# Cross-attention block followed by a top-two mixture-of-experts feed-forward layer

A Trainium2 kernel in raw Bass, and a series of changes to it. Each change is traced through the code, then its result is given.

The kernel first runs cross-attention with a residual over 16 tiles of 128 tokens, normalises the rows, computes gate logits, and picks two experts per token. It then works through `NF` = 40 expert tiles: GPSIMD gathers rows, the tensor engine multiplies them by the expert's weights in `up` and `down`, and GPSIMD scatters the weighted results into `acc` with an accumulating DMA. Operands are split into fp16 high and low parts, the high part mostly by the scalar engine and the low part mostly by the vector engine, and for the expert tiles `SP` turns both with DMA transposes into `ht` and, from tile 1 on, `xt`. Buffers such as `sg`, `hs`, `ht`, `xt` and `yb` have two slots chosen by `t % 2`. Each engine runs its own instruction stream, and explicit semaphore counts order the hand-overs of buffers and PSUM banks between engines.

## The inputs

The reference program's inputs, by name, type and shape:

~~~text
x: float32 [2, 1024, 256]
ctx_1024: float32 [2, 77, 256]
mask_BxSxS2_bk1: bool [2, 1024, 77]
L0_xattn_Wq: float32 [256, 1024]
L0_xattn_Wk: float32 [256, 1024]
L0_xattn_Wv: float32 [256, 1024]
L0_xattn_Wo: float32 [1024, 256]
L0_xattn_bo: float32 [256]
L0_ffn_w1: float32 [8, 704, 256]
L0_ffn_w2: float32 [8, 256, 704]
L0_ffn_w3: float32 [8, 704, 256]
L0_ffn_new_w1: float32 [1, 704, 256]
L0_ffn_new_w2: float32 [1, 256, 704]
L0_ffn_new_w3: float32 [1, 704, 256]
L0_ffn_gate_weight: float32 [8, 256]
L0_ffn_new_gate_weight: float32 [1, 256]
L0_ffn_gate_bias: float32 [1]
~~~

## The kernel

This version passes the check below. Parts that the changes do not touch are left out, as marked.

~~~python
from contextlib import ExitStack
import itertools
import numpy as np
import concourse.bass as bass
from concourse import mybir
F32, F16, BF16 = mybir.dt.float32, mybir.dt.float16, mybir.dt.bfloat16
I32, U32, U8 = mybir.dt.int32, mybir.dt.uint32, mybir.dt.uint8
ALU = mybir.AluOpType
ACT = mybir.ActivationFunctionType
AX = mybir.AxisListType
P = 128
B, N, D = 2, 1024, 256
T = B * N
J = 77
HEADS, DH = 16, 64
INNER = HEADS * DH
HJ = HEADS * J
HJP = 1280
NCH = HJP // P
PAIRS = HEADS // 2
PJ = 2 * J
KD = D // P
E9 = 9
HID = 704
HC = 6
HB = 2 * HID // P
HCUT = HID // P * P
NT = T // P
TPB = NT // B
NF = (2 * T - E9) // P + E9
TR = T + 2 * P
W13C = KD * 2 * HID
WC = W13C + HC * D
EARLY = 7
SLOTS = 3
# ... lines 36 to 38 left out
FAR = 65536.0
QC = WC // 4
SC_H = [6, 6, 4]
LN_EPS = 1e-5
SP_P, SP_B, SP_W = 1024.0, 64.0, 64.0
MASKED = -3.0e38
Z_ONE = 16.635532
C_ID, C_TRI, C_IOTA, C_LT, C_TOK, C_P = 0, 128, 256, 384, 465, 481
C_ALL = 483
def at_least(eng, sem, n):
    if n > 0:
        eng.wait_ge(sem, n)
def build(nc, x, ctxT, mask, wq, wk, wv, wo, bo, wt, gate, gbias, consts, out):
    with ExitStack() as ctx:
        def sb(name, shape, dt):
            return ctx.enter_context(nc.sbuf_tensor(name, shape, dt))
        def sem(name):
            return ctx.enter_context(nc.semaphore(name))
        def sems(name, n):
            return [sem(f"{name}{k}") for k in range(n)]
        acc = out
        xn2_rows = nc.dram_tensor("xn2_rows", [TR, D], F32, kind="Internal").ap()
# ... lines 61 to 80 left out
        WORK = 37328
        work = sb("work", [P, WORK], mybir.dt.uint8)
        ps = ctx.enter_context(nc.psum_tensor("ps", [P, 8, 512], F32))
# ... lines 84 to 90 left out
        LATE = EARLY * 2 * WC
# ... lines 92 to 124 left out
        ROUTE = o
        xbuf, o = view(work, o, [2, D], F32)
        xnb, o = view(work, o, [2, D], F32)
        ROUTE_MID = o
        ebuf0, o = view(work, o, [HJP], F32)
        ROUTE_END = o
# ... lines 131 to 185 left out
        R = {}
# ... lines 187 to 192 left out
            ("cwv", [2, NT], F32), ("sl", [2, NT], F32), ("sli", [2, NT], I32), ("pi", [2, NT], I32), ("ti", [2, NT], I32),
            ("pf", [2, NT], F16), ("tf", [2, NT], F16), ("val", [2, 2, NT], F16), ("pad", [NF2], F32), ("cws", [NF2], F32),
            ("ef", [NF2], F32), ("u1", [2, K1, 3, NF1], F16),
        ]:
            if name == "sel":
                assert o <= ROUTE_MID, (o, ROUTE_MID)
            if name == "slot":
                R["ecmp"], _ = view(work, o, [NF2, E9], F32)
            if name == "u1":
                R["ueq2"], o2 = view(work, o, [2, NT, NF2], F16)
            R[name], o = view(work, o, shape, dt)
            o = (o + 3) // 4 * 4
        assert max(o, o2) <= ROUTE_END, (o, o2, ROUTE_END)
        con_in, bc_in, ctx_in, mask_in = (sem(n) for n in ("con_in", "bc_in", "ctx_in", "mask_in"))
        wk_in, wq_in, wv_in = sems("wk_in", 2), sems("wq_in", 4), sems("wv_in", 2)
        wo_in, xall_in, half_mm = sems("wo_in", 2), sems("xall_in", 3), sem("half_mm")
        setup = sem("setup")
        cpy = sem("cpy")
        mask_ok = sem("mask_ok")
        stats1, stat1_ok, rstd1 = sem("stats1"), sem("stat1_ok"), sem("rstd1")
        vz_ok, kv_mm, k_ok = (sem(n) for n in ("vz_ok", "kv_mm", "k_ok"))
        v_half = sems("v_half", 2)
        a_mm, a_hi_ok, a_lo_ok = sem("a_mm"), sem("a_hi_ok"), sem("a_lo_ok")
        b_mm, b_hi_ok, b_lo_ok = sem("b_mm"), sem("b_hi_ok"), sem("b_lo_ok")
        w_in = sems("w_in", SLOTS)
        w_sc_ok, w_hi_ok, w_lo_ok = sem("w_sc_ok"), sem("w_hi_ok"), sem("w_lo_ok")
        x_in, xr_in = sems("x_in", 2), sems("xr_in", 2)
        x1_out, xn2_out, xn2_late = sems("x1_out", 2), sems("xn2_out", 2), sems("xn2_late", 2)
        xn_ok, xt_mm, xh_ok, xl_ok, sc_mm = (sem(n) for n in ("xn_ok", "xt_mm", "xh_ok", "xl_ok", "sc_mm"))
        max_ok, sub_ok, exp_ok, sum_ok, rec_ok, norm_ok = (sem(n) for n in (
            "max_ok", "sub_ok", "exp_ok", "sum_ok", "rec_ok", "norm_ok"))
        pt_mm, ph_ok, pl_ok, out_mm, xb_ok, x1_ok = (sem(n) for n in ("pt_mm", "ph_ok", "pl_ok", "out_mm", "xb_ok", "x1_ok"))
        st_ok, mv_ok, ve_ok, rstd_ok, xn2_ok = (sem(n) for n in ("st_ok", "mv_ok", "ve_ok", "rstd_ok", "xn2_ok"))
        xn2t_mm, xn2t_ok, gate_mm, lg_ok = (sem(n) for n in ("xn2t_mm", "xn2t_ok", "gate_mm", "lg_ok"))
        rt = sem("rt")
        cut_ok, max8_ok = sem("cut_ok"), sem("max8_ok")
        x0_mm, x0h_ok, x0l_ok = sem("x0_mm"), sem("x0h_ok"), sem("x0l_ok")
        s16_ok, rank_mm, top_ok, sig_ok, v1_ok, u1_ok, v2_ok, map_mm, idx_ok, eid_ok, tab_ok, held_ok = (sem(n) for n in (
            "s16_ok", "rank_mm", "top_ok", "sig_ok", "v1_ok", "u1_ok", "v2_ok", "map_mm", "idx_ok", "eid_ok", "tab_ok", "held_ok"))
        zero_ok, zero_out, clear = sem("zero_ok"), sem("zero_out"), sem("clear")
        g_in, s_out = sems("g_in", 2), sems("s_out", 2)
        fxh_ok, fxl_ok, w13_mm, silu_ok, h_ok = (sem(n) for n in (
            "fxh_ok", "fxl_ok", "w13_mm", "silu_ok", "h_ok"))
        hh_ok, hl_ok, w2_mm, y_ok = (sem(n) for n in ("hh_ok", "hl_ok", "w2_mm", "y_ok"))
        xt_in, ht_in = sems("xt_in", 2), sems("ht_in", 2)
        xv = x.rearrange("(i p) d -> i p d", p=P)
        LAG_OUT, LAG_X1, LAG_XN2, LAG_G = 2, 3, 4, 5
        W_STEP = 2
        W_PRE = 4
        WARM, WARM_IDS, WARM_OUT = 40, 30, 16
        def on(s, lag):
            return 0 <= s - lag < NT
        def cap(n):
            return min(n, NT)
        F_FIRST, F_LAST = -3, NF + 5
        Y_BANKS = (7, 4)
        def onf(s, lag):
            return 0 <= s - lag < NF
        def turned(eng, t):
            n = t // 2 + (t % 2)
            if t >= 0 and n > 0:
                eng.wait_ge(xt_in[t % 2], 16 * n)
        W_LAST = W_STEP + 2 * EARLY - W_PRE // 2
        def on_w(n):
            return W_STEP <= n < W_LAST
        def w_at(n):
            return W_PRE + 2 * (n - W_STEP)
        def w_place(c):
            if c < W_PRE:
                return 4 * EARLY - W_PRE + c
            return (c - W_PRE + 4) % (4 * EARLY - 4) if c < 4 * EARLY else c
        def w_chunk(c, plane):
            q = w_place(c)
            off = (q // 4) * 2 * WC + plane * WC + (q % 4) * QC
            return w_all[:, off:off + QC]
# ... lines 268 to 274 left out
        def head_col(h):
            return (h % 2 * PAIRS + h // 2) * J
        def chunk_heads(c, r):
            base = r * PAIRS * J
            lo, hi = max(c * P - base, 0), min((c + 1) * P - base, PAIRS * J)
            return range(lo // J, (hi - 1) // J + 1) if lo < hi else range(0)
        def b_bank(k):
            return ps[:, B_BANKS[k], :].rearrange("p (b d) -> p b d", b=B)
        K_BANKS, A_BANKS, V_BANKS = (4, 5, 6, 7), (0, 1, 2, 3), (4, 5, 6)
        B_CHUNKS, B_BANKS = (0, 5, 1, 6, 2, 8, 3, 7, 4, 9), (3, 4, 5, 6, 3, 4, 3, 4, 5, 6)
        RANK_BANK, ID_BANK, CW_BANK, X0_BANK = (0, 5), (1, 6), 5, 4
        WARM_BANK, WARM_LATE = 5, 2
        X_CUTS = (0, 2, 4, NT)
        S_CUTS = (0, 2, 4, 8, 12, NT)
        def rank_of(ph):
            n = (K1 if ph == 0 else NT) + 1
            return ps[:, RANK_BANK[ph], 0:n * E9].rearrange("p (i e) -> p i e", e=E9)
        def map_of(ph):
            if ph == 0:
                return [ps[:, ID_BANK[0], 0:NF1]] + [ps[:, CW_BANK, v * NF1:(v + 1) * NF1] for v in range(2)]
            return [ps[:, ID_BANK[1], v * NF2:(v + 1) * NF2] for v in range(3)]
        block = ctx.enter_context(nc.Block())
        @block.sync
        def _(sp):
# ... lines 299 to 304 left out
            def load_x_all(g):
                i0, i1 = X_CUTS[g], X_CUTS[g + 1]
                sp.dma_start(x_all[:, i0:i1], x_tiles[:, i0:i1]).then_inc(xall_in[g], 16)
            def load_wv(g):
                sp.dma_start(wv_sb[:, :, g * half:(g + 1) * half],
                             wv[:, g * half:(g + 1) * half].rearrange("(k p) n -> p k n", p=P)).then_inc(wv_in[g], 16)
            for g in range(4):
# ... lines 312 to 315 left out
                if g == 1:
                    sp.dma_start(con[:], consts).then_inc(con_in, 16)
                    load_wv(0)
            load_wv(1)
            sp.dma_start(mask32, mask).then_inc(mask_in, 16)
            load_x_all(1)
            for g in range(2):
                sp.dma_start(wo_sb[:, 4 * g:4 * g + 4],
                             wo[g * half:(g + 1) * half].rearrange("(m p) n -> p m n", p=P)).then_inc(wo_in[g], 16)
            def load_w(c):
                at_least(sp, w_lo_ok, c - SLOTS + 1)
                q = w_place(c)
                sp.dma_start(stage[:, c % SLOTS, :], wt[q // 4, :, q % 4 * QC:(q % 4 + 1) * QC]).then_inc(w_in[c % SLOTS], 16)
# ... lines 329 to 339 left out
            def load_x(i):
                at_least(sp, xn_ok, i - 1)
                sp.dma_start(xbuf[:, i % 2], xv[i]).then_inc(x_in[i % 2], 16)
            def load_xr(i):
                at_least(sp, x1_ok, i - 1)
                sp.dma_start(xrb[:, i % 2], xv[i]).then_inc(xr_in[i % 2], 16)
            def store_x1(i):
                sp.wait_ge(x1_ok, i + 1)
                sp.dma_start(acc[i * P:(i + 1) * P, :], x1b[:, i % 2]).then_inc(x1_out[i % 2], 16)
            def store_xn2(i):
                sp.wait_ge(xn2_ok, i + 1)
                landed = xn2_out[i % 2] if i < K1 else xn2_late[i % 2]
                sp.dma_start(xn2_rows[i * P:(i + 1) * P, :], xn2b[:, i % 2]).then_inc(landed, 16)
# ... lines 353 to 366 left out
                if n == W_LAST:
                    load_w(4 * EARLY)
                    load_w(4 * EARLY + 1)
                if n == W_LAST + 1:
                    load_w(4 * EARLY + 2)
            for n in range(NT + 1):
                step(n)
            store_x1(NT - 3)
            store_xn2(NT - 4)
            store_x1(NT - 2)
            store_xn2(NT - 3)
            load_w(4 * EARLY + 3)
            store_x1(NT - 1)
            store_xn2(NT - 2)
            def turn_hidden(t):
                at_least(sp, w2_mm, t - 1)
                sp.wait_ge(hl_ok, t + 1)
                sp.dma_start_transpose(out=ht[:, t % 2], in_=hs[:, t % 2]).then_inc(ht_in[t % 2], 16)
            def turn_tokens(t):
                at_least(sp, w13_mm, 4 * (t - 1))
                sp.wait_ge(fxl_ok, t)
                sp.dma_start_transpose(out=xt[:, t % 2], in_=xs[:, t % 2]).then_inc(xt_in[t % 2], 16)
            def fstep(n):
                if n == -1:
                    sp.wait_ge(out_mm, NT)
                if n == 1:
                    sp.wait_ge(x1_ok, NT)
                    for k in range(2):
                        sp.wait_ge(x1_out[k], 16 * NT // 2)
                if onf(n, 1):
                    turn_hidden(n - 1)
                if onf(n, -2) and n > -2:
                    turn_tokens(n + 2)
                if n == -1:
                    store_xn2(NT - 1)
                    load_w(4 * E9 - 4)
                    load_w(4 * E9 - 3)
                if n == 0:
                    load_w(4 * E9 - 2)
                if n == 3:
                    load_w(4 * E9 - 1)
            for n in range(F_FIRST, F_LAST):
                fstep(n)
            for k in range(2):
                sp.wait_ge(s_out[k], 16 * (NF // 2))
        @block.tensor
        def _(pe):
            def head_values(w, m, bank):
                for k in range(KD):
                    mm = pe.matmul(ps[:, bank, 0:B * J], w[:, k, m * P:(m + 1) * P], ctx_sb[:, k, :],
                                   start=(k == 0), stop=(k == KD - 1))
                mm.then_inc(kv_mm, 1)
            def key_side(m):
                pe.wait_ge(k_ok, PAIRS if m >= 2 else m + 1)
                pe.wait_ge(wq_in[m // 2], 16)
                at_least(pe, a_lo_ok, 2 * m - 2)
# ... lines 423 to 430 left out
            def value_side(m):
                pe.wait_ge(wv_in[m // (PAIRS // 2)], 16)
                for r in range(2):
                    at_least(pe, v_half[r], m - 2)
                head_values(wv_sb, m, V_BANKS[m % 3])
            def b_terms(k, r):
                return [(k, r, b, m) for b in range(B) for m in chunk_heads(B_CHUNKS[k], r)]
            def b_product(k, r, b, m, start=False, stop=False):
                rows, cols = slice(r * DH, (r + 1) * DH), slice(B_CHUNKS[k] * P, (B_CHUNKS[k] + 1) * P)
                return pe.matmul(b_bank(k)[:, b], vz[rows, m % 3, b, cols], wo_sb[rows, m, :], start=start, stop=stop,
                                 skip_group_check=True)
            def make_b(g):
                at_least(pe, b_lo_ok, (0, 0, 2, 6, 6)[g])
                for half in range(2):
                    pe.wait_ge(wo_in[half], 16)
                    pe.wait_ge(v_half[half], PAIRS)
                even, odd = b_terms(2 * g, 0), b_terms(2 * g + 1, 1)
                rest = b_terms(2 * g, 1)
                assert len(even) == len(odd)
                for i in range(len(even)):
                    end = i == len(even) - 1
                    mm = b_product(*even[i], start=(i == 0), stop=(end and not rest))
                    if end:
                        mm.then_inc(half_mm if rest else b_mm, 1)
                    mm = b_product(*odd[i], start=(i == 0), stop=end)
                    if end:
                        mm.then_inc(b_mm, 1)
                if rest:
                    pe.wait_ge(half_mm, 1)
                    for i in range(len(rest)):
                        mm = b_product(*rest[i], stop=(i == len(rest) - 1))
                    mm.then_inc(b_mm, 1)
            def warm(n, bank):
                for _ in range(n):
                    pe.matmul(ps[:, bank, 0:P], onesb[:], onesb[:], start=True, stop=True)
# ... lines 466 to 557 left out
            def second_map():
                for q in range(2 * NT):
                    pe.wait_ge(v2_ok, q // 8 + 1)
                    hot = vhot2a[:, q, :] if q < V2 else vhot2b[:, q - V2, :]
                    mm = pe.matmul(ps[:, ID_BANK[1], 0:3 * NF2], hot, u2[:, q // NT, q % NT].rearrange("p v t -> p (v t)"),
                                   start=(q == 0), stop=(q == 2 * NT - 1))
                mm.then_inc(map_mm, 1)
# ... lines 565 to 634 left out
            drain()
            def weights(off, n):
                return w_all[:, bass.ds(off, n)]
            def up(t, wbase, after_gates):
                if t == 0:
                    pe.wait_ge(x0l_ok, 1)
# ... lines 641 to 643 left out
                for c in range(4):
                    if c < 2:
                        at_least(pe, silu_ok, 2 * t + (c - 1))
                    else:
                        at_least(pe, h_ok, 2 * t + (c - 3))
                    for k in range(KD):
                        for n, (block, pl) in enumerate(((k, 0), (KD + k, 0), (k, 1))):
                            off = pl * WC + k * 2 * HID + c * half
                            mm = pe.matmul(ps[:, c, 0:half], xt[:, t % 2, block, :], weights(wbase + off, half),
                                           start=(k == 0 and n == 0), stop=(k == KD - 1 and n == 2))
                    mm.then_inc(w13_mm, 1)
                    if c == 1:
                        after_gates()
            def down(t, wbase):
                at_least(pe, y_ok, t - 1)
                pe.wait_ge(ht_in[t % 2], (t // 2) * 16 + 16)
                for c in range(HC):
                    terms = ((c, 0), (HC + c, 0), (c, 1)) if c < HC - 1 else ((c, 0), (c, 1))
                    for n, (block, pl) in enumerate(terms):
                        mm = pe.matmul(ps[:, Y_BANKS[t % 2], 0:D], ht[:, t % 2, block, :],
                                       weights(wbase + (pl * WC + W13C + c * D), D),
                                       start=(c == 0 and n == 0), stop=(c == HC - 1 and n == 1))
                mm.then_inc(w2_mm, 1)
            def expert(t):
                pe.wait_ge(eid_ok, 1 if t < NF1 else 2)
                return pe.value_load(eid[0:1, t:t + 1], min_val=0, max_val=E9 - 1)
            eids = {0: expert(0)}
            def next_expert(t):
                if t < NF:
                    eids[t] = expert(t)
            pe.wait_ge(w_lo_ok, 4 * EARLY)
            for s in range(NF + 2):
                if s < NF:
                    if s < 8:
                        pe.wait_ge(w_lo_ok, eids[s] * 4 + 4)
                    elif s == 8:
                        pe.wait_ge(w_lo_ok, 4 * E9)
                    up(s, eids[s] * (2 * WC), lambda: next_expert(s + 1))
                if s == 0:
                    gate_turn(NT - 1)
                    gate_logits(NT - 1)
                if s == 2:
                    pe.wait_ge(lg_ok, NT)
                    first_weights()
                if s == 3:
                    ranks(1)
                if s == 10:
                    second_map()
                if s >= 2:
                    down(s - 2, eids.pop(s - 2) * (2 * WC))
        @block.scalar
        def _(act):
            def a_high(h):
                act.wait_ge(a_mm, h + 1)
                act.activation(a_hi[:, :, :, head_col(h):head_col(h) + J],
                               ps[:, A_BANKS[h % 4], 0:KD * B * J].rearrange("p (k b j) -> p k b j", k=KD, b=B),
                               ACT.Copy).then_inc(a_hi_ok, 1)
            def v_even(m):
                rows, j0 = slice(0, DH), head_col(2 * m)
                act.wait_ge(kv_mm, PAIRS + m + 1)
                act.activation(vz[rows, m % 3, :, j0:j0 + J],
                               ps[rows, V_BANKS[m % 3], 0:B * J].rearrange("p (b j) -> p b j", b=B),
                               ACT.Copy).then_inc(v_half[0], 1)
            for m in range(PAIRS):
                act.wait_ge(kv_mm, m + 1)
                act.activation(kt[:, m, :], ps[:, K_BANKS[m % 4], 0:B * J], ACT.Copy).then_inc(k_ok, 1)
            def b_high(g):
                act.wait_ge(b_mm, 2 * g + 2)
                for k in (2 * g, 2 * g + 1):
                    act.activation(b_hi[:, :, B_CHUNKS[k], :], b_bank(k), ACT.Copy, scale=SP_B).then_inc(b_hi_ok, 1)
            def normalise(i):
                at_least(act, x_in[i % 2], (i // 2) * 16)
# ... lines 716 to 720 left out
            def w_high(c):
                act.wait_ge(w_in[c % SLOTS], c // SLOTS * 16 + 16)
                act.activation(stage[:, c % SLOTS, :], stage[:, c % SLOTS, :], ACT.Copy, scale=SP_W).then_inc(w_sc_ok, 1)
                act.wait_ge(w_sc_ok, c + 1)
                act.activation(w_chunk(c, 0), stage[:, c % SLOTS, :], ACT.Copy).then_inc(w_hi_ok, 1)
            def w_direct(c):
                act.wait_ge(w_in[c % SLOTS], c // SLOTS * 16 + 16)
                act.activation(w_chunk(c, 0), stage[:, c % SLOTS, :], ACT.Copy, scale=SP_W).then_inc(w_hi_ok, 1)
            def x_high(i):
                act.wait_ge(xt_mm, i + 1)
                at_least(act, sc_mm, 3 * (i - 1))
                act.activation(x_h[:, i % 2], ps[:, 7, 0:D].rearrange("p (k t) -> p k t", k=KD), ACT.Copy).then_inc(xh_ok, 1)
            def exp(i):
                act.wait_ge(sub_ok, 3 * i + 3)
                act.activation(ebuf[i % 2][:, 0:HJ], ebuf[i % 2][:, 0:HJ], ACT.Exp, scale=DH ** -0.5).then_inc(exp_ok, 1)
            def p_high(i):
                at_least(act, out_mm, i)
                for g, (c0, c1) in enumerate(((0, 4), (4, 8), (8, 10))):
                    act.wait_ge(pt_mm, 3 * i + g + 1)
                    act.activation(pt_h[:, c0:c1, :], ps[:, 3 + g, 0:(c1 - c0) * P].rearrange("p (c t) -> p c t", t=P),
                                   ACT.Copy, scale=SP_P).then_inc(ph_ok, 1)
            def gate_copy(i):
                act.wait_ge(xn2t_mm, i + 1)
                at_least(act, gate_mm, i)
                act.activation(xn2t, ps[:, 7, 0:D].rearrange("p (k t) -> p k t", k=KD), ACT.Copy).then_inc(xn2t_ok, 1)
            def sigmoids():
                act.wait_ge(top_ok, NT)
                act.activation(R["sgm"], top_val[:, 0:2 * NT].rearrange("p (i k) -> p k i", k=2), ACT.Sigmoid).then_inc(sig_ok, 1)
            def step(n):
# ... lines 750 to 774 left out
                if n == W_STEP + (4 * EARLY - 4 - W_PRE) // 2:
                    act.wait_ge(stat1_ok, len(S_CUTS) - 1)
                if n == NT - 1:
                    gate_copy(n - LAG_G)
# ... lines 779 to 789 left out
            def first_high():
                act.wait_ge(x0_mm, 1)
                act.activation(xt[:, 0, 0:KD, :], ps[:, X0_BANK, 0:D].rearrange("p (k t) -> p k t", k=KD),
                               ACT.Copy).then_inc(x0h_ok, 1)
            def key_pair(m):
                a_high(2 * m)
                a_high(2 * m + 1)
# ... lines 797 to 821 left out
            w_direct(4 * EARLY + 2)
            def fx_high(t):
                turned(act, t - 2)
                act.wait_ge(g_in[t % 2], (t // 2) * 16 + 16)
                act.activation(xs[:, t % 2, 0:D], xg[:, t % 2], ACT.Copy).then_inc(fxh_ok, 1)
            def silu(t):
                at_least(act, hl_ok, t - 1)
                for c in range(2):
                    act.wait_ge(w13_mm, 4 * t + c + 1)
                    act.activation(sg[:, t % 2, c * HID // 2:(c + 1) * HID // 2], ps[:, c, 0:HID // 2], ACT.Silu,
                                   scale=1.0 / SP_W).then_inc(silu_ok, 1)
            def h_high(t):
                at_least(act, ht_in[t % 2], (t // 2) * 16)
                act.wait_ge(h_ok, 2 * t + 2)
                act.activation(hs[:, t % 2, 0:HID], sg[:, t % 2], ACT.Copy).then_inc(hh_ok, 1)
            def weigh(t):
                act.wait_ge(w2_mm, t + 1)
                at_least(act, s_out[t % 2], (t // 2) * 16)
                act.activation(yb[:, t % 2], ps[:, Y_BANKS[t % 2], 0:D], ACT.Copy, scale=cw_all[:, t:t + 1]).then_inc(y_ok, 1)
            def fstep(n):
                if onf(n, 1):
                    h_high(n - 1)
                if onf(n, -2) and n > -2:
                    fx_high(n + 2)
                if n == -1:
                    gate_copy(NT - 2)
                    w_direct(4 * EARLY + 3)
                    act.wait_ge(out_mm, NT)
                if n == 4:
                    w_direct(4 * E9 - 1)
                if n == 1:
                    sigmoids()
                if onf(n, 0):
                    silu(n)
                if n == 0:
                    gate_copy(NT - 1)
                if n == 3:
                    act.wait_ge(tab_ok, 1)
                    for k in range(2):
                        act.wait_ge(x1_out[k], 16 * NT // 2)
                    stored(act, NT - 2)
                    stored(act, NT - 1)
                if n == NF1 + 3:
                    act.wait_ge(tab_ok, 2)
                if onf(n, 3):
                    weigh(n - 3)
                if n == 2:
                    act.wait_ge(map_mm, 2)
                    w_direct(4 * E9 - 4)
                    w_direct(4 * E9 - 3)
                if n == 3:
                    w_direct(4 * E9 - 2)
# ... lines 874 to 876 left out
        def _(dve):
# ... lines 878 to 883 left out
            def v_odd(m):
                rows, j0 = slice(DH, P), head_col(2 * m + 1)
                dve.wait_ge(kv_mm, PAIRS + m + 1)
                dve.tensor_copy(vz[rows, m % 3, :, j0:j0 + J],
                                ps[rows, V_BANKS[m % 3], 0:B * J].rearrange("p (b j) -> p b j", b=B)).then_inc(v_half[1], 1)
            def b_low(g):
                for k in (2 * g, 2 * g + 1):
                    c = B_CHUNKS[k]
                    dve.wait_ge(b_hi_ok, k + 1)
                    dve.scalar_tensor_tensor(out=b_lo[:, :, c, :], in0=b_bank(k), scalar=SP_B, in1=b_hi[:, :, c, :],
                                             op0=ALU.mult, op1=ALU.subtract).then_inc(b_lo_ok, 1)
            def stats1_of(i0, i1):
                for i in range(i0, i1):
                    dve.bn_stats(st_all[:, i % 4], x_all[:, i, :]).then_inc(stats1, 1)
# ... lines 898 to 902 left out
            def a_low(m):
                for h in (2 * m, 2 * m + 1):
                    dve.wait_ge(a_hi_ok, h + 1)
                    src = ps[:, A_BANKS[h % 4], 0:KD * B * J].rearrange("p (k b j) -> p k b j", k=KD, b=B)
                    cols = slice(head_col(h), head_col(h) + J)
                    dve.tensor_tensor(a_lo[:, :, :, cols], src, a_hi[:, :, :, cols], ALU.subtract).then_inc(a_lo_ok, 1)
            dve.wait_ge(xall_in[0], 16)
            stats1_of(0, 2)
            aggregate1(0)
            def x_low(i):
                dve.wait_ge(xh_ok, i + 1)
                dve.tensor_tensor(x_l[:, i % 2], ps[:, 7, 0:D].rearrange("p (k t) -> p k t", k=KD), x_h[:, i % 2],
                                  ALU.subtract).then_inc(xl_ok, 1)
            def score_banks():
                h0 = 0
# ... lines 918 to 920 left out
            def maxima(i):
                for c, (h0, nh, src) in enumerate(score_banks()):
                    dve.wait_ge(sc_mm, 3 * i + (c + 1))
                    dve.tensor_reduce(mx[:, i % 2, h0:h0 + nh], src, AX.X, ALU.max).then_inc(max_ok, 1)
            def shift(i):
                at_least(dve, pt_mm, 3 * (i - 1))
                for c, (h0, nh, src) in enumerate(score_banks()):
                    dve.wait_ge(max_ok, 3 * i + (c + 1))
                    dve.tensor_tensor(ebuf[i % 2][:, h0 * J:(h0 + nh) * J].rearrange("p (h j) -> p h j", j=J), src,
                                      mx[:, i % 2, h0:h0 + nh].unsqueeze(2).to_broadcast([P, nh, J]),
                                      ALU.subtract).then_inc(sub_ok, 1)
            def sums(i):
                dve.wait_ge(exp_ok, i + 1)
# ... lines 934 to 938 left out
            def p_low(i):
                for g, (c0, c1) in enumerate(((0, 4), (4, 8), (8, 10))):
                    dve.wait_ge(ph_ok, 3 * i + g + 1)
                    dve.scalar_tensor_tensor(out=pt_l[:, c0:c1, :],
                                             in0=ps[:, 3 + g, 0:(c1 - c0) * P].rearrange("p (c t) -> p c t", t=P),
                                             scalar=SP_P, in1=pt_h[:, c0:c1, :], op0=ALU.mult,
                                             op1=ALU.subtract).then_inc(pl_ok, 1)
            def residual(i):
                dve.wait_ge(out_mm, i + 1)
# ... lines 948 to 952 left out
            def stats(i):
                dve.wait_ge(x1_ok, i + 1)
                dve.bn_stats(st6[:, i % 2], x1b[:, i % 2]).then_inc(st_ok, 1)
# ... lines 956 to 966 left out
            def logits(i):
                dve.wait_ge(gate_mm, i + 1)
                dve.tensor_tensor(lg[:, i, :], ps[:, 7, D:D + E9], gb_b[:], ALU.add).then_inc(lg_ok, 1)
            def pick(i):
                val, idx = top_val[:, 2 * i:2 * i + 8], top_idx[:, 2 * i:2 * i + 8]
                dve.wait_ge(lg_ok, i + 1)
                dve.tensor_scalar(lg[:, i, :], lg[:, i, :], Z_ONE, None, ALU.min).then_inc(cut_ok, 1)
                dve.wait_ge(cut_ok, i + 1)
                at_least(dve, top_ok, i)
# ... lines 976 to 978 left out
            def w_rest(c):
                dve.wait_ge(w_lo_ok, c)
                dve.wait_ge(w_hi_ok, c + 1)
                dve.scalar_tensor_tensor(out=w_chunk(c, 1), in0=stage[:, c % SLOTS, :], scalar=SP_W, in1=w_chunk(c, 0),
                                         op0=ALU.mult, op1=ALU.subtract).then_inc(w_lo_ok, 1)
            count = [0]
            def link(ins):
                count[0] += 1
                ins.then_inc(rt, 1)
                dve.wait_ge(rt, count[0])
            r = R
            lt = con[:, C_LT:C_LT + E9 * E9].rearrange("p (a b) -> p a b", b=E9)
            def by_expert(a, n):
                return a.unsqueeze(1).to_broadcast([P, n, E9])
            def experts_of(ph):
# ... lines 994 to 996 left out
                idx = top_idx[:, 0:2 * NT].rearrange("p (i k) -> p k i", k=2)[:, :, lo:hi]
                dve.wait_ge(top_ok, hi)
                for k in range(2):
                    ins = dve.tensor_tensor(oh[:, k], by_expert(con[:, C_IOTA:C_IOTA + E9], n),
                                            idx[:, k].unsqueeze(2).to_broadcast([P, n, E9]), ALU.is_equal)
                link(ins)
                dve.tensor_tensor(s16[:, 0:hi, :], r["oh"][:, 0, 0:hi], r["oh"][:, 1, 0:hi], ALU.add).then_inc(s16_ok, 1)
            def tiles_of(total):
                link(total)
# ... lines 1006 to 1021 left out
            def tile_hot(out, n, nf):
                return dve.tensor_tensor(out, r["tf"][:, :, 0:n].unsqueeze(3).to_broadcast([P, 2, n, nf]),
                                         iota16[:, 0:nf].unsqueeze(1).unsqueeze(1).to_broadcast([P, 2, n, nf]), ALU.is_equal)
            def tile_value(out, hot, v, n, nf):
                val = r["val"][:, v - 1, :, 0:n] if v else con[:, C_TOK:C_TOK + n].unsqueeze(1).to_broadcast([P, 2, n])
                return dve.tensor_tensor(out, hot, val.unsqueeze(3).to_broadcast([P, 2, n, nf]), ALU.mult)
            def row_hot(out, pf, n):
                return dve.tensor_tensor(out, iota16[:].unsqueeze(1).to_broadcast([P, n, P]),
                                         pf.unsqueeze(2).to_broadcast([P, n, P]), ALU.is_equal)
# ... lines 1031 to 1046 left out
            def rows_of(ph):
                lo, n = (0, NF1) if ph == 0 else (NF1, NF2)
                tab = map_of(ph)
                dve.wait_ge(map_mm, 1 if ph == 0 else 3)
                for odd in range(2):
                    ins = dve.tensor_scalar(r["pad"][:, odd:n:2], tab[0][:, odd:n:2], 0.0, con[:, C_P + odd:C_P + odd + 1],
# ... lines 1053 to 1058 left out
                link(dve.tensor_reduce(r["ef"][:, 0:n], r["ecmp"][:, 0:n], AX.X, ALU.add))
                dve.tensor_scalar(eid[:, lo:lo + n], r["ef"][:, 0:n], float(E9 - 1), None, ALU.min).then_inc(eid_ok, 1)
            def held_of(ph):
                lo, n = (0, NF1) if ph == 0 else (NF1, NF2)
                dve.wait_ge(eid_ok, ph + 1)
                link(dve.tensor_tensor(r["ef"][:, 0:n - 1], eid[:, lo + 1:lo + n], eid[:, lo:lo + n - 1], ALU.not_equal))
                dve.tensor_scalar(held[:, lo + 1:lo + n], r["ef"][:, 0:n - 1], 16.0, None, ALU.mult).then_inc(held_ok, 1)
            def shares():
                v1, v2 = r["val"][:, 0], r["val"][:, 1]
# ... lines 1068 to 1074 left out
            def tile_weights(ph):
                lo, n = (0, NF1) if ph == 0 else (NF1, NF2)
                tab = map_of(ph)
                dve.wait_ge(map_mm, 2 if ph == 0 else 3)
                link(dve.tensor_copy(r["cws"][:, 0:n], tab[1]))
                link(dve.tensor_tensor(r["cws"][:, 0:n], tab[2], r["cws"][:, 0:n], ALU.add))
                dve.tensor_scalar(cw_all[:, lo:lo + n], r["cws"][:, 0:n], 1.0 / SP_W, None, ALU.mult).then_inc(tab_ok, 1)
            def second_counts():
                rank = rank_of(1)
# ... lines 1084 to 1096 left out
            def second_rows(g):
                hot = vhot2a[:, 8 * g:8 * g + 8, :] if 8 * g < V2 else vhot2b[:, 8 * g - V2:8 * g + 8 - V2, :]
                pf = r["pf"].rearrange("p k i -> p (k i)")[:, 8 * g:8 * g + 8]
                row_hot(hot, pf, 8).then_inc(v2_ok, 1)
            def step(n):
                if on(n, 1):
                    sums(n - 1)
                if n == 1:
                    b_low(1)
                    b_low(2)
                    dve.wait_ge(xall_in[2], 16)
                    stats1_of(4, 6)
                if n == 2:
# ... lines 1110 to 1143 left out
            def first_low():
                dve.wait_ge(x0h_ok, 1)
                dve.tensor_tensor(xt[:, 0, KD:2 * KD, :], ps[:, X0_BANK, 0:D].rearrange("p (k t) -> p k t", k=KD),
                                  xt[:, 0, 0:KD, :], ALU.subtract).then_inc(x0l_ok, 1)
            def drain():
                dve.wait_ge(xt_mm, NT)
# ... lines 1150 to 1190 left out
            for m in (6, 7):
                v_odd(m)
            dve.wait_ge(xall_in[1], 16)
            stats1_of(2, 4)
            aggregate1(1)
# ... lines 1196 to 1198 left out
            def first_shares():
                shares()
                link(tile_value(r["u1"][:, :, :, 1, :], ueq1, 1, K1, NF1))
                tile_value(r["u1"][:, :, :, 2, :], ueq1, 2, K1, NF1).then_inc(u1_ok, 1)
            def fx_low(t):
                dve.wait_ge(fxh_ok, t)
                dve.tensor_tensor(xs[:, t % 2, D:2 * D], xg[:, t % 2], xs[:, t % 2, 0:D], ALU.subtract).then_inc(fxl_ok, 1)
            def hidden(t):
                for c in range(2):
                    cols = slice(c * HID // 2, (c + 1) * HID // 2)
                    dve.wait_ge(silu_ok, 2 * t + c + 1)
                    dve.wait_ge(w13_mm, 4 * t + c + 3)
                    dve.scalar_tensor_tensor(out=sg[:, t % 2, cols], in0=ps[:, 2 + c, 0:HID // 2], scalar=1.0 / SP_W,
                                             in1=sg[:, t % 2, cols], op0=ALU.mult, op1=ALU.mult).then_inc(h_ok, 1)
            def h_low(t):
                dve.wait_ge(hh_ok, t + 1)
                dve.tensor_tensor(hs[:, t % 2, HID:HC * P], sg[:, t % 2, HCUT:HID], hs[:, t % 2, HCUT:HID], ALU.subtract)
                dve.tensor_tensor(hs[:, t % 2, HC * P:HB * P], sg[:, t % 2, 0:HCUT], hs[:, t % 2, 0:HCUT],
                                  ALU.subtract).then_inc(hl_ok, 1)
            def fstep(n):
                if onf(n, 1):
                    h_low(n - 1)
                if n == 3:
                    tile_weights(0)
                if onf(n, -2) and n > -2:
                    fx_low(n + 2)
                if n == -1:
                    w_rest(4 * EARLY + 2)
                    normalise2(NT - 1)
                    logits(NT - 2)
                    pick(NT - 2)
                    w_rest(4 * EARLY + 3)
                if n == 4:
                    w_rest(4 * E9 - 1)
                if onf(n, 0):
                    hidden(n)
                if n == 0:
                    logits(NT - 1)
                    pick(NT - 1)
                    experts_of(1)
                if n == 1:
                    first_shares()
                if n == 2:
                    w_rest(4 * E9 - 4)
                    w_rest(4 * E9 - 3)
                if n == 3:
                    w_rest(4 * E9 - 2)
                    second_counts()
                if n == 4:
                    second_slots()
                if n == 5:
                    link(tile_hot(r["ueq2"], NT, NF2))
                    tile_value(u2[:, :, :, 0, :], r["ueq2"], 0, NT, NF2)
                if n == 6:
                    for v in range(1, 3):
                        tile_value(u2[:, :, :, v, :], r["ueq2"], v, NT, NF2)
                if n == 7:
                    for k in range(2):
                        dve.wait_ge(x1_out[k], 16 * NT // 2)
                    stored(dve, NT - 2)
                    stored(dve, NT - 1)
                if n in (7, 8):
                    for g in range(2):
                        second_rows(2 * (n - 7) + g)
                if n == 10:
                    rows_of(1)
                if n == 11:
                    tile_weights(1)
                    held_of(1)
# ... lines 1268 to 1270 left out
        def _(pool):
            def rstd_first(g):
                i = slice(*S_CUTS[g:g + 2])
                pool.wait_ge(stat1_ok, g + 1)
                pool.tensor_scalar(rstd_all[:, i], mv_all[:, i, 1], LN_EPS, None, ALU.add).then_inc(rstd1, 1)
                pool.tensor_scalar(nmr_all[:, i], mv_all[:, i, 0], -1.0, None, ALU.mult).then_inc(rstd1, 1)
                pool.wait_ge(rstd1, 4 * g + 2)
                pool.tensor_tensor(rstd_all[:, i], rstd_all[:, i], mhalf[:, i], ALU.pow).then_inc(rstd1, 1)
# ... lines 1279 to 1283 left out
            pool.tensor_copy(trib[:], con[:, C_TRI:C_TRI + P])
            pool.tensor_copy(iota16[:], con[:, C_IOTA:C_IOTA + P]).then_inc(setup, 1)
            pool.wait_ge(cpy, 1)
            rstd_first(0)
            pool.wait_ge(mask_in, 16)
            pool.tensor_scalar(maskb, mask8, MASKED, None, ALU.mult).then_inc(mask_ok, 1)
            rstd_first(1)
            def w_low(c):
                pool.wait_ge(w_hi_ok, c + 1)
                pool.tensor_tensor(w_chunk(c, 1), stage[:, c % SLOTS, :], w_chunk(c, 0), ALU.subtract).then_inc(w_lo_ok, 1)
            def norm(i):
                pool.wait_ge(rec_ok, i + 1)
                e3 = ebuf[i % 2][:, 0:HJ].rearrange("p (h j) -> p h j", j=J)
                pool.tensor_tensor(e3, e3, rr[:, i % 2].unsqueeze(2).to_broadcast([P, HEADS, J]), ALU.mult).then_inc(norm_ok, 1)
            def bias(i):
                pool.wait_ge(xr_in[i % 2], (i // 2) * 16 + 16)
                pool.tensor_tensor(xrb[:, i % 2], xrb[:, i % 2], bo_b[:], ALU.add).then_inc(xb_ok, 1)
# ... lines 1301 to 1335 left out
            def gather(t):
                at_least(pool, g_in[t % 2], (t // 2) * 16)
                if t == 2:
                    pool.wait_ge(x0_mm, 1)
                at_least(pool, fxl_ok, t - 2)
                pool.indirect_dma_start(out=xg[:, t % 2], out_offset=None, in_=xn2_rows[0:K1 * P, :] if t < NF1 else xn2_rows,
                                        in_offset=bass.IndirectOffsetOnAxis(ap=idx_all[:, t:t + 1], axis=0)
                                        ).then_inc(g_in[t % 2], 16)
            def held_by(t):
                if t < 3 or t == NF1 or t >= NF:
                    return None
                pool.wait_ge(held_ok, 1 if t < NF1 else 2)
                return pool.value_load(held[0:1, t:t + 1], min_val=0, max_val=16)
            def scatter(t, more):
                landed = (t + 1) // 2 * 16
                at_least(pool, s_out[t % 2], (t // 2) * 16)
                pool.wait_ge(y_ok, t + 1)
                if more is None:
                    at_least(pool, s_out[1 - t % 2], landed)
                else:
                    pool.wait_ge(s_out[1 - t % 2], more + (landed - 16))
                    pool.sem_inc(clear, 1)
                pool.indirect_dma_start(out=acc, out_offset=bass.IndirectOffsetOnAxis(ap=idx_all[:, t:t + 1], axis=0),
                                        in_=yb[:, t % 2], in_offset=None, compute_op=ALU.add).then_inc(s_out[t % 2], 16)
            more = {}
            def fstep(n):
                if n == 4:
                    for k in range(2):
                        pool.wait_ge(x1_out[k], 16 * NT // 2)
                if onf(n, 4):
                    scatter(n - 4, more.pop(n - 4, None))
                    more[n - 3] = held_by(n - 3)
                if n + 3 == NF1:
                    pool.wait_ge(idx_ok, 2)
                    stored(pool, NT - 2)
                    stored(pool, NT - 1)
                if n == -1:
                    rstd(NT - 2)
                    rstd(NT - 1)
                if onf(n, -3):
                    gather(n + 3)
# ... lines 1377 to 1389 left out
def kernel(**inputs):
# ... lines 1391 to 1415 left out
    for name, v in arrays.items():
        v = np.ascontiguousarray(v)
        ins["in_" + name] = v
        args.append(nc.dram_tensor("in_" + name, v.shape, mybir.dt.from_np(v.dtype), kind="ExternalInput").ap())
    out = nc.dram_tensor("out_rows", (TR, D), F32, kind="ExternalOutput").ap()
# ... lines 1421 to 1424 left out
~~~

## The check

Each version is built for the chip and then run in the instruction-level simulator with its race detector on. The run must end, and the outputs must be finite and agree with the reference within bounds. A version can fail by a data race (a PSUM bank conflict among them), a semaphore race, a deadlock, NaN or inf, wrong values, a read of memory that it has not written, or a refusal by the build. The simulator fills memory that was never written with NaN and refuses most reads of bytes that still belong to an earlier tile.

## Change 1, to the kernel above

~~~diff
--- before.py
+++ after.py
@@ -235,6 +235,7 @@
             "fxh_ok", "fxl_ok", "w13_mm", "silu_ok", "h_ok"))
         hh_ok, hl_ok, w2_mm, y_ok = (sem(n) for n in ("hh_ok", "hl_ok", "w2_mm", "y_ok"))
         xt_in, ht_in = sems("xt_in", 2), sems("ht_in", 2)
+        end_mm, endh_ok, endl_ok = sem("end_mm"), sem("endh_ok"), sem("endl_ok")
         xv = x.rearrange("(i p) d -> i p d", p=P)
         LAG_OUT, LAG_X1, LAG_XN2, LAG_G = 2, 3, 4, 5
         W_STEP = 2
@@ -245,7 +246,8 @@
         def cap(n):
             return min(n, NT)
         F_FIRST, F_LAST = -3, NF + 5
-        Y_BANKS = (7, 4)
+        Y_BANKS, END_BANKS, T_END = (7, 4), (5, 6), NF - 1
+        end_lo = xt[:, T_END % 2, 0, :]
         def onf(s, lag):
             return 0 <= s - lag < NF
         def turned(eng, t):
@@ -379,6 +381,8 @@
             store_x1(NT - 1)
             store_xn2(NT - 2)
             def turn_hidden(t):
+                if t == T_END:
+                    return
                 at_least(sp, w2_mm, t - 1)
                 sp.wait_ge(hl_ok, t + 1)
                 sp.dma_start_transpose(out=ht[:, t % 2], in_=hs[:, t % 2]).then_inc(ht_in[t % 2], 16)
@@ -656,14 +660,28 @@
                         after_gates()
             def down(t, wbase):
                 at_least(pe, y_ok, t - 1)
-                pe.wait_ge(ht_in[t % 2], (t // 2) * 16 + 16)
+                if t == T_END:
+                    pe.wait_ge(endh_ok, 3)
+                    pe.wait_ge(endl_ok, 2)
+                else:
+                    pe.wait_ge(ht_in[t % 2], (t // 2) * 16 + 16)
                 for c in range(HC):
                     terms = ((c, 0), (HC + c, 0), (c, 1)) if c < HC - 1 else ((c, 0), (c, 1))
+                    if t == T_END and c == HC - 1:
+                        terms = ((c, 0), (None, 0), (c, 1))
                     for n, (block, pl) in enumerate(terms):
-                        mm = pe.matmul(ps[:, Y_BANKS[t % 2], 0:D], ht[:, t % 2, block, :],
-                                       weights(wbase + (pl * WC + W13C + c * D), D),
-                                       start=(c == 0 and n == 0), stop=(c == HC - 1 and n == 1))
+                        lhs = end_lo if block is None else ht[:, t % 2, block, :]
+                        mm = pe.matmul(ps[:, Y_BANKS[t % 2], 0:D], lhs, weights(wbase + (pl * WC + W13C + c * D), D),
+                                       start=(c == 0 and n == 0), stop=(c == HC - 1 and n == len(terms) - 1))
                 mm.then_inc(w2_mm, 1)
+            def end_turn():
+                pe.wait_ge(h_ok, 2 * NF)
+                for g, blocks in enumerate((range(4), range(4, HC))):
+                    for c in blocks:
+                        w = min(P, HID - c * P)
+                        mm = pe.transpose(ps[0:w, END_BANKS[g], (c % 4) * P:(c % 4 + 1) * P],
+                                          sg[:, T_END % 2, c * P:c * P + w], con[:, C_ID:C_ID + P])
+                    mm.then_inc(end_mm, 1)
             def expert(t):
                 pe.wait_ge(eid_ok, 1 if t < NF1 else 2)
                 return pe.value_load(eid[0:1, t:t + 1], min_val=0, max_val=E9 - 1)
@@ -691,6 +709,8 @@
                     second_map()
                 if s >= 2:
                     down(s - 2, eids.pop(s - 2) * (2 * WC))
+                if s == T_END:
+                    end_turn()
         @block.scalar
         def _(act):
             def a_high(h):
@@ -834,11 +854,24 @@
                 at_least(act, ht_in[t % 2], (t // 2) * 16)
                 act.wait_ge(h_ok, 2 * t + 2)
                 act.activation(hs[:, t % 2, 0:HID], sg[:, t % 2], ACT.Copy).then_inc(hh_ok, 1)
+            def end_high(g):
+                act.wait_ge(end_mm, g + 1)
+                src = ps[:, END_BANKS[g], :].rearrange("p (c t) -> p c t", t=P)
+                if g == 0:
+                    act.activation(ht[:, T_END % 2, 0:4, :], src, ACT.Copy).then_inc(endh_ok, 1)
+                else:
+                    act.activation(ht[:, T_END % 2, 4, :], src[:, 0, :], ACT.Copy).then_inc(endh_ok, 1)
+                    act.activation(ht[0:P // 2, T_END % 2, 5, :], src[0:P // 2, 1, :], ACT.Copy).then_inc(endh_ok, 1)
             def weigh(t):
                 act.wait_ge(w2_mm, t + 1)
                 at_least(act, s_out[t % 2], (t // 2) * 16)
                 act.activation(yb[:, t % 2], ps[:, Y_BANKS[t % 2], 0:D], ACT.Copy, scale=cw_all[:, t:t + 1]).then_inc(y_ok, 1)
             def fstep(n):
+                if n == T_END + 1:
+                    weigh(n - 3)
+                    for g in range(2):
+                        end_high(g)
+                    return
                 if onf(n, 1):
                     h_high(n - 1)
                 if onf(n, -2) and n > -2:
@@ -1215,7 +1248,25 @@
                 dve.tensor_tensor(hs[:, t % 2, HID:HC * P], sg[:, t % 2, HCUT:HID], hs[:, t % 2, HCUT:HID], ALU.subtract)
                 dve.tensor_tensor(hs[:, t % 2, HC * P:HB * P], sg[:, t % 2, 0:HCUT], hs[:, t % 2, 0:HCUT],
                                   ALU.subtract).then_inc(hl_ok, 1)
+            def end_low(g):
+                src = ps[:, END_BANKS[g], :].rearrange("p (c t) -> p c t", t=P)
+                hi = ht[:, T_END % 2]
+                if g == 0:
+                    dve.wait_ge(end_mm, 1)
+                    dve.memset(hi[P // 2:P, 5, :], 0.0)
+                    dve.memset(end_lo[P // 2:P, :], 0.0)
+                    dve.wait_ge(endh_ok, 1)
+                    dve.tensor_tensor(hi[:, HC:HC + 4, :], src, hi[:, 0:4, :], ALU.subtract).then_inc(endl_ok, 1)
+                else:
+                    dve.wait_ge(endh_ok, 2)
+                    dve.tensor_tensor(hi[:, HC + 4, :], src[:, 0, :], hi[:, 4, :], ALU.subtract)
+                    dve.wait_ge(endh_ok, 3)
+                    dve.tensor_tensor(end_lo[0:P // 2, :], src[0:P // 2, 1, :], hi[0:P // 2, 5, :], ALU.subtract).then_inc(endl_ok, 1)
             def fstep(n):
+                if n == T_END + 1:
+                    for g in range(2):
+                        end_low(g)
+                    return
                 if onf(n, 1):
                     h_low(n - 1)
                 if n == 3:
@@ -1349,12 +1400,12 @@
             def scatter(t, more):
                 landed = (t + 1) // 2 * 16
                 at_least(pool, s_out[t % 2], (t // 2) * 16)
-                pool.wait_ge(y_ok, t + 1)
                 if more is None:
                     at_least(pool, s_out[1 - t % 2], landed)
                 else:
                     pool.wait_ge(s_out[1 - t % 2], more + (landed - 16))
                     pool.sem_inc(clear, 1)
+                pool.wait_ge(y_ok, t + 1)
                 pool.indirect_dma_start(out=acc, out_offset=bass.IndirectOffsetOnAxis(ap=idx_all[:, t:t + 1], axis=0),
                                         in_=yb[:, t % 2], in_offset=None, compute_op=ALU.add).then_inc(s_out[t % 2], 16)
             more = {}
~~~

The last tile's hidden activations are now transposed on the tensor engine into `END_BANKS` and split by `end_high` and `end_low`, replacing `turn_hidden`'s DMA, and `scatter` waits on `y_ok` later. Two things are to be checked: whether the `h_ok` wait in `end_turn` covers every `sg` column it transposes, and whether `end_high` and `end_low` never access bank 6 of `ps` at the same time.

`hidden` adds one to `h_ok` for each half tile: columns 0-351 of `sg`, then 352-703. `NF` is 40, so `pe.wait_ge(h_ok, 2 * NF)` asks for 80, a count that exists only once the second half of tile 39 is written. The six transposed blocks end at column 703, so every column is final when they are read.

Bank 6 is `END_BANKS[1]` and holds blocks 4 and 5. `end_high(1)` reads it twice: block 4 on 128 partitions, raising `endh_ok` to 2, then block 5 on partitions 0-63, raising it to 3. `end_low(1)` passes `dve.wait_ge(endh_ok, 2)` and reads `src[:, 0, :]` on partitions 0-127; its wait for 3 comes only after that read.

At count 2 the scalar engine's second read and the vector engine's first read may both run, in the same bank and in partitions 0-63. The Trainium skill's PSUM page counts two engines in one bank and quadrant as a collision, reads against reads and disjoint columns included. Nothing orders this pair.

Verdict: it fails with a data race.

Result: the version failed with a data race.

~~~text
PsumBankConflict: PSUM bank conflict (core 0): DVE READ(ps) and the earlier Activation READ(ps) both use PSUM bank 6, partitions 0-31, and nothing orders them: the earlier instruction is Activation instruction #419 and engine DVE is only synchronized with Activation instructions through #418. Two engines may not access one 2048-byte PSUM bank within the same 32-partition quadrant at the same time, reads included and whether or not their bytes overlap (here partitions 0-63 on Activation and 0-127 on DVE): the bank is one single-ported RAM per partition and the hardware does not arbitrate. On trn2 the NEFF runs to completion and NRT reports TRAINIUM_NC_ERROR_TYPE_PSUM_COLLISION (NRT_EXEC_COMPLETED_WITH_ERR, code 1004), a colliding read can return corrupted data and a colliding Activation or DVE write is mostly dropped; measured for every pairing of a PE write, an Activation read or write and a DVE read or write in one block, clean across quadrants and across banks. Order the two with a semaphore wait, or put them on different banks. (neuron-cc's scheduler fences such pairs, in a pass concourse does not run; Tile serializes the accesses to each PSUM bank.)
[cut]
~~~

## Change 2, to the kernel above

~~~diff
--- before.py
+++ after.py
@@ -235,6 +235,7 @@
             "fxh_ok", "fxl_ok", "w13_mm", "silu_ok", "h_ok"))
         hh_ok, hl_ok, w2_mm, y_ok = (sem(n) for n in ("hh_ok", "hl_ok", "w2_mm", "y_ok"))
         xt_in, ht_in = sems("xt_in", 2), sems("ht_in", 2)
+        end_mm, endh_ok, endl_ok = sem("end_mm"), sem("endh_ok"), sem("endl_ok")
         xv = x.rearrange("(i p) d -> i p d", p=P)
         LAG_OUT, LAG_X1, LAG_XN2, LAG_G = 2, 3, 4, 5
         W_STEP = 2
@@ -245,7 +246,8 @@
         def cap(n):
             return min(n, NT)
         F_FIRST, F_LAST = -3, NF + 5
-        Y_BANKS = (7, 4)
+        Y_BANKS, END_BANKS, T_END = (7, 4), (5, 6), NF - 1
+        end_lo = xt[:, T_END % 2, 0, :]
         def onf(s, lag):
             return 0 <= s - lag < NF
         def turned(eng, t):
@@ -379,6 +381,8 @@
             store_x1(NT - 1)
             store_xn2(NT - 2)
             def turn_hidden(t):
+                if t == T_END:
+                    return
                 at_least(sp, w2_mm, t - 1)
                 sp.wait_ge(hl_ok, t + 1)
                 sp.dma_start_transpose(out=ht[:, t % 2], in_=hs[:, t % 2]).then_inc(ht_in[t % 2], 16)
@@ -656,14 +660,28 @@
                         after_gates()
             def down(t, wbase):
                 at_least(pe, y_ok, t - 1)
-                pe.wait_ge(ht_in[t % 2], (t // 2) * 16 + 16)
+                if t == T_END:
+                    pe.wait_ge(endh_ok, 3)
+                    pe.wait_ge(endl_ok, 2)
+                else:
+                    pe.wait_ge(ht_in[t % 2], (t // 2) * 16 + 16)
                 for c in range(HC):
                     terms = ((c, 0), (HC + c, 0), (c, 1)) if c < HC - 1 else ((c, 0), (c, 1))
+                    if t == T_END and c == HC - 1:
+                        terms = ((c, 0), (None, 0), (c, 1))
                     for n, (block, pl) in enumerate(terms):
-                        mm = pe.matmul(ps[:, Y_BANKS[t % 2], 0:D], ht[:, t % 2, block, :],
-                                       weights(wbase + (pl * WC + W13C + c * D), D),
-                                       start=(c == 0 and n == 0), stop=(c == HC - 1 and n == 1))
+                        lhs = end_lo if block is None else ht[:, t % 2, block, :]
+                        mm = pe.matmul(ps[:, Y_BANKS[t % 2], 0:D], lhs, weights(wbase + (pl * WC + W13C + c * D), D),
+                                       start=(c == 0 and n == 0), stop=(c == HC - 1 and n == len(terms) - 1))
                 mm.then_inc(w2_mm, 1)
+            def end_turn():
+                for g, blocks in enumerate((range(4), range(4, HC))):
+                    pe.wait_ge(h_ok, 2 * T_END + 1 + g)
+                    for c in blocks:
+                        w = min(P, HID - c * P)
+                        mm = pe.transpose(ps[0:w, END_BANKS[g], (c % 4) * P:(c % 4 + 1) * P],
+                                          sg[:, T_END % 2, c * P:c * P + w], con[:, C_ID:C_ID + P])
+                    mm.then_inc(end_mm, 1)
             def expert(t):
                 pe.wait_ge(eid_ok, 1 if t < NF1 else 2)
                 return pe.value_load(eid[0:1, t:t + 1], min_val=0, max_val=E9 - 1)
@@ -691,6 +709,8 @@
                     second_map()
                 if s >= 2:
                     down(s - 2, eids.pop(s - 2) * (2 * WC))
+                if s == T_END:
+                    end_turn()
         @block.scalar
         def _(act):
             def a_high(h):
@@ -834,11 +854,24 @@
                 at_least(act, ht_in[t % 2], (t // 2) * 16)
                 act.wait_ge(h_ok, 2 * t + 2)
                 act.activation(hs[:, t % 2, 0:HID], sg[:, t % 2], ACT.Copy).then_inc(hh_ok, 1)
+            def end_high(g):
+                act.wait_ge(end_mm, g + 1)
+                src = ps[:, END_BANKS[g], :].rearrange("p (c t) -> p c t", t=P)
+                if g == 0:
+                    act.activation(ht[:, T_END % 2, 0:4, :], src, ACT.Copy).then_inc(endh_ok, 1)
+                else:
+                    act.activation(ht[:, T_END % 2, 4, :], src[:, 0, :], ACT.Copy).then_inc(endh_ok, 1)
+                    act.activation(ht[0:P // 2, T_END % 2, 5, :], src[0:P // 2, 1, :], ACT.Copy).then_inc(endh_ok, 1)
             def weigh(t):
                 act.wait_ge(w2_mm, t + 1)
                 at_least(act, s_out[t % 2], (t // 2) * 16)
                 act.activation(yb[:, t % 2], ps[:, Y_BANKS[t % 2], 0:D], ACT.Copy, scale=cw_all[:, t:t + 1]).then_inc(y_ok, 1)
             def fstep(n):
+                if n == T_END + 1:
+                    weigh(n - 3)
+                    for g in range(2):
+                        end_high(g)
+                    return
                 if onf(n, 1):
                     h_high(n - 1)
                 if onf(n, -2) and n > -2:
@@ -1215,7 +1248,25 @@
                 dve.tensor_tensor(hs[:, t % 2, HID:HC * P], sg[:, t % 2, HCUT:HID], hs[:, t % 2, HCUT:HID], ALU.subtract)
                 dve.tensor_tensor(hs[:, t % 2, HC * P:HB * P], sg[:, t % 2, 0:HCUT], hs[:, t % 2, 0:HCUT],
                                   ALU.subtract).then_inc(hl_ok, 1)
+            def end_low(g):
+                src = ps[:, END_BANKS[g], :].rearrange("p (c t) -> p c t", t=P)
+                hi = ht[:, T_END % 2]
+                if g == 0:
+                    dve.wait_ge(end_mm, 1)
+                    dve.memset(hi[P // 2:P, 5, :], 0.0)
+                    dve.memset(end_lo[P // 2:P, :], 0.0)
+                    dve.wait_ge(endh_ok, 1)
+                    dve.tensor_tensor(hi[:, HC:HC + 4, :], src, hi[:, 0:4, :], ALU.subtract).then_inc(endl_ok, 1)
+                else:
+                    dve.wait_ge(endh_ok, 2)
+                    dve.tensor_tensor(hi[:, HC + 4, :], src[:, 0, :], hi[:, 4, :], ALU.subtract)
+                    dve.wait_ge(endh_ok, 3)
+                    dve.tensor_tensor(end_lo[0:P // 2, :], src[0:P // 2, 1, :], hi[0:P // 2, 5, :], ALU.subtract).then_inc(endl_ok, 1)
             def fstep(n):
+                if n == T_END + 1:
+                    for g in range(2):
+                        end_low(g)
+                    return
                 if onf(n, 1):
                     h_low(n - 1)
                 if n == 3:
@@ -1349,12 +1400,12 @@
             def scatter(t, more):
                 landed = (t + 1) // 2 * 16
                 at_least(pool, s_out[t % 2], (t // 2) * 16)
-                pool.wait_ge(y_ok, t + 1)
                 if more is None:
                     at_least(pool, s_out[1 - t % 2], landed)
                 else:
                     pool.wait_ge(s_out[1 - t % 2], more + (landed - 16))
                     pool.sem_inc(clear, 1)
+                pool.wait_ge(y_ok, t + 1)
                 pool.indirect_dma_start(out=acc, out_offset=bass.IndirectOffsetOnAxis(ap=idx_all[:, t:t + 1], axis=0),
                                         in_=yb[:, t % 2], in_offset=None, compute_op=ALU.add).then_inc(s_out[t % 2], 16)
             more = {}
~~~

The last tile's hidden activations are transposed on the tensor engine in two groups, each behind its own `h_ok` wait, then split by `end_high` and `end_low`; `scatter` waits on `y_ok` later. Two things are to be checked: whether each group's `h_ok` count covers all the `sg` columns that group reads, and whether `end_high` and `end_low` never access bank 6 of `ps` at the same time.

`hidden` processes `sg` in halves, columns 0-351 and then 352-703, with one `h_ok` for each. `T_END` is 39, so `pe.wait_ge(h_ok, 2 * T_END + 1 + g)` asks for 79 before group 0 and 80 before group 1. Group 0 is `range(4)`, columns 0-511; its block 2 spans 256-383 and crosses column 352.

Count 79 covers only the first half of tile 39, and behind it stands `silu_ok` at 79, also the first half. `up(39)` waits for `silu_ok` no higher than 78. The tensor engine can therefore transpose block 2 while the second `ACT.Silu` is still writing columns 352 onward, and before `hidden` multiplies them. Those columns enter `END_BANKS` stale or unfinished: a data race.

On bank 6 there is a second fault. `end_low(1)` reads it at `endh_ok` 2, when `end_high(1)` may be reading block 5 there. That pair needs `end_mm` at 2, which follows group 0's transposes, so the `sg` race is met first.

Verdict: it fails with a data race.

Result: the version failed with a data race.

~~~text
RaceCondition: Single-core race (core 0)
READ(work) without proper synchronization with prior op WRITE(work) which is Activation instruction #414, but this READ is only synchronized with Activation instructions through #413.
Prior Instruction I-12523 : ACT Activation wait:S[w13_mm]>=158 out=[dt.float32@work_set+2592:[[9332, 128], [1, 352]]] in=[dt.float32@ps_set+512:[[4096, 128], [1, 352]], 0, 0.015625, 0] func=ActivationFunctionType.Silu  update:S[silu_ok]++1
Current Instruction I-11279 :  PE Matmult out=[dt.float32@ps_set+2816:[[4096, 128], [1, 128]]] in=[dt.float32@con_set:[[483, 128], [1, 128]], dt.float32@work_set+2496:[[9332, 128], [1, 128]]] start_tensor_calc=True stop_tensor_calc=True is_transpose=True tile_size=(128, 128) tile_position=(0, 0) 
~~~

## Change 3, to the kernel above

This one passes the check and is taken as given; later changes start from it.

~~~diff
--- before.py
+++ after.py
@@ -245,7 +245,7 @@
         def cap(n):
             return min(n, NT)
         F_FIRST, F_LAST = -3, NF + 5
-        Y_BANKS = (7, 4)
+        Y_BANKS, END_BANKS, T_END = (7, 4), (5, 6), NF - 1
         def onf(s, lag):
             return 0 <= s - lag < NF
         def turned(eng, t):
~~~

## Change 4, on top of change 3

~~~diff
--- before.py
+++ after.py
@@ -235,6 +235,7 @@
             "fxh_ok", "fxl_ok", "w13_mm", "silu_ok", "h_ok"))
         hh_ok, hl_ok, w2_mm, y_ok = (sem(n) for n in ("hh_ok", "hl_ok", "w2_mm", "y_ok"))
         xt_in, ht_in = sems("xt_in", 2), sems("ht_in", 2)
+        end_mm, endh_ok, endl_ok = sem("end_mm"), sem("endh_ok"), sem("endl_ok")
         xv = x.rearrange("(i p) d -> i p d", p=P)
         LAG_OUT, LAG_X1, LAG_XN2, LAG_G = 2, 3, 4, 5
         W_STEP = 2
@@ -246,6 +247,7 @@
             return min(n, NT)
         F_FIRST, F_LAST = -3, NF + 5
         Y_BANKS, END_BANKS, T_END = (7, 4), (5, 6), NF - 1
+        end_lo = xt[:, T_END % 2, 0, :]
         def onf(s, lag):
             return 0 <= s - lag < NF
         def turned(eng, t):
@@ -379,6 +381,8 @@
             store_x1(NT - 1)
             store_xn2(NT - 2)
             def turn_hidden(t):
+                if t == T_END:
+                    return
                 at_least(sp, w2_mm, t - 1)
                 sp.wait_ge(hl_ok, t + 1)
                 sp.dma_start_transpose(out=ht[:, t % 2], in_=hs[:, t % 2]).then_inc(ht_in[t % 2], 16)
@@ -656,14 +660,28 @@
                         after_gates()
             def down(t, wbase):
                 at_least(pe, y_ok, t - 1)
-                pe.wait_ge(ht_in[t % 2], (t // 2) * 16 + 16)
+                if t == T_END:
+                    pe.wait_ge(endh_ok, 2)
+                    pe.wait_ge(endl_ok, 2)
+                else:
+                    pe.wait_ge(ht_in[t % 2], (t // 2) * 16 + 16)
                 for c in range(HC):
                     terms = ((c, 0), (HC + c, 0), (c, 1)) if c < HC - 1 else ((c, 0), (c, 1))
+                    if t == T_END and c == HC - 1:
+                        terms = ((c, 0), (None, 0), (c, 1))
                     for n, (block, pl) in enumerate(terms):
-                        mm = pe.matmul(ps[:, Y_BANKS[t % 2], 0:D], ht[:, t % 2, block, :],
-                                       weights(wbase + (pl * WC + W13C + c * D), D),
-                                       start=(c == 0 and n == 0), stop=(c == HC - 1 and n == 1))
+                        lhs = end_lo if block is None else ht[:, t % 2, block, :]
+                        mm = pe.matmul(ps[:, Y_BANKS[t % 2], 0:D], lhs, weights(wbase + (pl * WC + W13C + c * D), D),
+                                       start=(c == 0 and n == 0), stop=(c == HC - 1 and n == len(terms) - 1))
                 mm.then_inc(w2_mm, 1)
+            def end_turn():
+                pe.wait_ge(h_ok, 2 * NF)
+                for g, blocks in enumerate((range(4), range(4, HC))):
+                    for c in blocks:
+                        w = min(P, HID - c * P)
+                        mm = pe.transpose(ps[0:w, END_BANKS[g], (c % 4) * P:(c % 4 + 1) * P],
+                                          sg[:, T_END % 2, c * P:c * P + w], con[:, C_ID:C_ID + P])
+                    mm.then_inc(end_mm, 1)
             def expert(t):
                 pe.wait_ge(eid_ok, 1 if t < NF1 else 2)
                 return pe.value_load(eid[0:1, t:t + 1], min_val=0, max_val=E9 - 1)
@@ -691,6 +709,8 @@
                     second_map()
                 if s >= 2:
                     down(s - 2, eids.pop(s - 2) * (2 * WC))
+                if s == T_END:
+                    end_turn()
         @block.scalar
         def _(act):
             def a_high(h):
@@ -834,11 +854,24 @@
                 at_least(act, ht_in[t % 2], (t // 2) * 16)
                 act.wait_ge(h_ok, 2 * t + 2)
                 act.activation(hs[:, t % 2, 0:HID], sg[:, t % 2], ACT.Copy).then_inc(hh_ok, 1)
+            def end_high(g):
+                act.wait_ge(end_mm, g + 1)
+                src = ps[:, END_BANKS[g], :].rearrange("p (c t) -> p c t", t=P)
+                if g == 0:
+                    act.activation(ht[:, T_END % 2, 0:4, :], src, ACT.Copy).then_inc(endh_ok, 1)
+                else:
+                    act.activation(ht[:, T_END % 2, 4, :], src[:, 0, :], ACT.Copy).then_inc(endh_ok, 1)
+                    act.activation(ht[0:P // 2, T_END % 2, 5, :], src[0:P // 2, 1, :], ACT.Copy).then_inc(endh_ok, 1)
             def weigh(t):
                 act.wait_ge(w2_mm, t + 1)
                 at_least(act, s_out[t % 2], (t // 2) * 16)
                 act.activation(yb[:, t % 2], ps[:, Y_BANKS[t % 2], 0:D], ACT.Copy, scale=cw_all[:, t:t + 1]).then_inc(y_ok, 1)
             def fstep(n):
+                if n == T_END + 1:
+                    weigh(n - 3)
+                    for g in range(2):
+                        end_high(g)
+                    return
                 if onf(n, 1):
                     h_high(n - 1)
                 if onf(n, -2) and n > -2:
@@ -1215,7 +1248,24 @@
                 dve.tensor_tensor(hs[:, t % 2, HID:HC * P], sg[:, t % 2, HCUT:HID], hs[:, t % 2, HCUT:HID], ALU.subtract)
                 dve.tensor_tensor(hs[:, t % 2, HC * P:HB * P], sg[:, t % 2, 0:HCUT], hs[:, t % 2, 0:HCUT],
                                   ALU.subtract).then_inc(hl_ok, 1)
+            def end_low(g):
+                src = ps[:, END_BANKS[g], :].rearrange("p (c t) -> p c t", t=P)
+                hi = ht[:, T_END % 2]
+                if g == 0:
+                    dve.wait_ge(end_mm, 1)
+                    dve.memset(hi[P // 2:P, 5, :], 0.0)
+                    dve.memset(end_lo[P // 2:P, :], 0.0)
+                    dve.wait_ge(endh_ok, 1)
+                    dve.tensor_tensor(hi[:, HC:HC + 4, :], src, hi[:, 0:4, :], ALU.subtract).then_inc(endl_ok, 1)
+                else:
+                    dve.wait_ge(endh_ok, 3)
+                    dve.tensor_tensor(hi[:, HC + 4, :], src[:, 0, :], hi[:, 4, :], ALU.subtract)
+                    dve.tensor_tensor(end_lo[0:P // 2, :], src[0:P // 2, 1, :], hi[0:P // 2, 5, :], ALU.subtract).then_inc(endl_ok, 1)
             def fstep(n):
+                if n == T_END + 1:
+                    for g in range(2):
+                        end_low(g)
+                    return
                 if onf(n, 1):
                     h_low(n - 1)
                 if n == 3:
@@ -1349,12 +1399,12 @@
             def scatter(t, more):
                 landed = (t + 1) // 2 * 16
                 at_least(pool, s_out[t % 2], (t // 2) * 16)
-                pool.wait_ge(y_ok, t + 1)
                 if more is None:
                     at_least(pool, s_out[1 - t % 2], landed)
                 else:
                     pool.wait_ge(s_out[1 - t % 2], more + (landed - 16))
                     pool.sem_inc(clear, 1)
+                pool.wait_ge(y_ok, t + 1)
                 pool.indirect_dma_start(out=acc, out_offset=bass.IndirectOffsetOnAxis(ap=idx_all[:, t:t + 1], axis=0),
                                         in_=yb[:, t % 2], in_offset=None, compute_op=ALU.add).then_inc(s_out[t % 2], 16)
             more = {}
~~~

The last tile's hidden activations are transposed on the tensor engine and split by `end_high` and `end_low`, `down` waits on `endh_ok` and `endl_ok` for that tile, and `scatter` waits on `y_ok` later. Two things are to be checked: whether `up` has finished reading the `xt` block behind `end_lo` before it is overwritten, and whether `down`'s waits cover all three `end_high` writes to `ht`.

`end_lo` is `xt[:, T_END % 2, 0, :]`; `T_END` is 39, so this is block 0 of slot 1. `up(39)` reads it at `s` 39, ahead of `end_turn()` in the same pass. The memset of `end_lo` follows `dve.wait_ge(end_mm, 1)`, and its subtract follows `endh_ok` 3, which itself needs `end_mm` 2. The Trainium skill's TensorE page says that matmuls complete in program order, so either count of `end_mm` shows `up(39)` finished. `turn_tokens` stops at tile 39, since `onf(n, -2)` needs `n + 2 < NF`.

The three writes in `end_high` raise `endh_ok` to 1, 2 and 3. `pe.wait_ge(endh_ok, 2)` alone would leave out the third, block 5 on rows 0-63. The next line is `pe.wait_ge(endl_ok, 2)`, and `endl_ok` reaches 2 only through the last subtract of `end_low(1)`, which stands behind `dve.wait_ge(endh_ok, 3)`. Passing it implies all three writes.

That same wait for 3 precedes both vector reads of bank 6, so both scalar reads there are over.

Verdict: it passes the check.

Result: the version passed the check.
